# A change to a kernel

A Trainium2 kernel in raw Bass. Each change is traced through the code before it is run; then its result is given, and at the end why.

## The inputs

From the reference program:

~~~python
kernel_name = 'mk_flamingo_gated_d1_seqx_r4_3bbf6c'
~~~

The reference program's inputs, by name, type and shape:

~~~text
x: float32 [16, 256, 256]
ctx_1024: float32 [16, 256, 256]
g_xattn: float32 [1]
g_ffn: float32 [1]
L0_xattn_Wq: float32 [256, 256]
L0_xattn_bq: float32 [256]
L0_xattn_Wk: float32 [256, 256]
L0_xattn_bk: float32 [256]
L0_xattn_Wv: float32 [256, 256]
L0_xattn_bv: float32 [256]
L0_xattn_Wo: float32 [256, 256]
L0_xattn_bo: float32 [256]
L0_ffn_w_router: float32 [256, 8]
L0_ffn_w1: float32 [8, 256, 512]
L0_ffn_w3: float32 [8, 256, 512]
L0_ffn_w2: float32 [8, 512, 256]
L0_ffn_ws1: float32 [256, 512]
L0_ffn_ws3: float32 [256, 512]
L0_ffn_ws2: float32 [512, 256]
~~~

## The kernel

This version passes the check below. Parts that the changes do not touch are left out, as marked.

~~~python
from contextlib import ExitStack
import numpy as np
import concourse.bass as bass
from concourse import mybir
F32 = mybir.dt.float32
F32R = mybir.dt.float32r
I32 = mybir.dt.int32
U32 = mybir.dt.uint32
ALU = mybir.AluOpType
ACT = mybir.ActivationFunctionType
AX = mybir.AxisListType.X
P = 128
NB, L, E = 16, 256, 256
H, D = 16, 16
NX, HID = 8, 512
TC = L // P
# ... lines 17 to 19 left out
R = 3
# ... lines 21 to 25 left out
PAIRS = H // 2
# ... lines 27 to 29 left out
WP = 3
# ... lines 31 to 33 left out
REG = NTOK + 2 * TR
# ... lines 35 to 40 left out
SHARED = 2
# ... lines 42 to 44 left out
NST = NTOK // P
NS = NTOK // TR
XW = E + 1
# ... lines 48 to 54 left out
C_PAD = C_MH + 1
C_T2 = C_PAD + 1
C_T3 = C_T2 + NST
CW = C_T3 + NST
# ... lines 59 to 76 left out
def moved(e, sem, value):
    if isinstance(value, int) and value <= 0:
        return
    e.wait_ge(sem, value)
class Batch:
    def __init__(self, b):
        self.b = b
        self.slot = b % R
        self.turn = b // R
        self.v_slot = b % RV
        self.x_slot = b % RX
        self.c_slot = b % RC
    def n(self, per=1, k=0):
        return self.b * per + k
def build(nc, x, ctxT, gates, wT, bqk, bv, bo, wr, wall, cst, out):
    with ExitStack() as keep:
        def sem(name):
            return keep.enter_context(nc.semaphore(name))
        def sb(stack, name, shape, dt=F32):
            return stack.enter_context(nc.sbuf_tensor(name, shape, dt))
        qk_d = nc.dram_tensor("qk_d", (R, 8, P, L), F32, kind="Internal").ap()
        xs_d = nc.dram_tensor("xs_d", (NX * REG, XW), F32, kind="Internal").ap()
        yd = nc.dram_tensor("y_d", (2 * NTOK + P, E), F32, kind="Internal").ap()
        xT_d = nc.dram_tensor("xT_d", (NB, P, EC * L), F32, kind="Internal").ap()
        x2_d = nc.dram_tensor("x2_d", (NB, P, TC * E), F32, kind="Internal").ap()
        K = sb(keep, "consts", [P, CW])
        ident = K[:, C_ID:C_ID + P]
# ... lines 104 to 110 left out
        tab = sb(keep, "table", [1, TW], I32)
# ... lines 112 to 115 left out
        with ExitStack() as a:
            wt_h = sb(a, "wt_h", [P, 3, EC, E], F32R)
            wt_l = sb(a, "wt_l", [P, 3, EC, E], F32R)
            bqk_s = sb(a, "bqk_s", [P, 4])
            bv_s = sb(a, "bv_s", [P, EC, P])
            c_s = sb(a, "c_s", [P, EC, L])
            xn_s = sb(a, "xn_s", [P, TC, E])
            xnT_h = sb(a, "xnT_h", [P, EC, L], F32R)
            xnT_l = sb(a, "xnT_l", [P, EC, L], F32R)
            c_h = [sb(a, f"c_h{i}", [P, EC, L], F32R) for i in range(RC)]
            c_l = [sb(a, f"c_l{i}", [P, EC, L], F32R) for i in range(RC)]
            qk_s = sb(a, "qk_s", [P, 8, L], F32R)
            q4 = [sb(a, f"q4_{i}", [P, H // 2, L], F32R) for i in range(R)]
            k4 = [sb(a, f"k4_{i}", [P, H // 2, L], F32R) for i in range(R)]
            x_s = [sb(a, f"x_{i}", [P, TC, E]) for i in range(RX)]
# ... lines 131 to 134 left out
            mx = [sb(a, f"row_max_{i}", [P, TC, H]) for i in range(R)]
            mT = sb(a, "minus_max_T", [H, L], F32R)
            wo_h = sb(a, "wo_h", [P, EC, E], F32R)
            wo_l = sb(a, "wo_l", [P, EC, E], F32R)
            gbo = sb(a, "gated_bo", [P, E])
            wr_s = sb(a, "wr_s", [P, EC, NX])
            bst2 = sb(a, "bn_st2", [P, TC, 6])
            bmv2 = sb(a, "bn_mv2", [P, TC, 2])
            rstd2 = sb(a, "rstd2", [P, TC])
            pT = sb(a, "probs_T", [P, 8, TC * L])
            wt_raw = pT[:, 0:4, :]
            oT_s = [sb(a, f"oT_{i}", [P, 4, L]) for i in range(2)]
            rsum = sb(a, "rsum", [P, TC, H])
            o_s = sb(a, "o_s", [P, TC, E])
            oT_h = sb(a, "oT_h", [P, EC, L], F32R)
            oT_l = sb(a, "oT_l", [P, EC, L], F32R)
            x2_s = sb(a, "x2_s", [P, TC, E])
            xn2_s = [sb(a, f"xn2_{i}", [P, TC, XW]) for i in range(R)]
            xn2T = sb(a, "xn2T", [P, EC, L])
            m8 = sb(a, "logits_sorted", [P, TC, NX])
            top = sb(a, "logits_order", [P, TC, NX], U32)
            lgd = [sb(a, f"logits_less_max{i}", [P, TC, NX]) for i in range(R)]
            ex = [sb(a, f"router_exp{i}", [P, TC, NX]) for i in range(R)]
            oh = sb(a, "one_hot", [P, TC, 2, NX])
            msk = sb(a, "mask", [P, TC, NX])
            pr = sb(a, "products", [P, TC, 2, NX])
            ssum = sb(a, "score_sum", [P, TC])
# ... lines 162 to 168 stand in the diff
            xg_l = sb(m, "xg_l", [P, EC, TR], F32R)
            sg = sb(m, "sg", [P, FC, TR])
            gg = sb(m, "gg", [P, FC, TR])
            gT_h = sb(m, "gT_h", [P, FC, TR], F32R)
            gT_l = sb(m, "gT_l", [P, FC, TR], F32R)
            ysh = sb(m, "y_shared", [P, EARLY, TS * E])
# ... lines 175 to 181 left out
            yg = sb(m, "y_pairs", [P, NB, TS, 2, E])
            x2a = sb(m, "x2_all", [P, NB, TS * E])
            xg = sb(m, "xg", [P, TS, XW])
            y_s = sb(m, "y_s", [P, TS, E])
            go = sb(m, "go", [P, 2])
            to = sb(m, "y_rows", [P, TS], I32)
            dlt = sb(m, "list_shift", [P, NX])
            o_o = [sb(m, f"oo_{i}", [P, TS, E]) for i in range(2)]
# ... lines 190 to 199 left out
        SS = keep.enter_context(nc.psum_tensor("bank_ss", [P, 1024], F32))
        SM = keep.enter_context(nc.psum_tensor("bank_sm", [P, 1024], F32))
        bank = [SS[:, 0:512], SS[:, 512:1024], SM[:, 0:512], SM[:, 512:1024]]
        bank += [keep.enter_context(nc.psum_tensor(f"bank{i}", [P, 512], F32)) for i in range(4, 8)]
        T2, T0, T1 = bank[5], bank[6], bank[7]
        OT = [bank[4][:, 0:L], bank[4][:, L:2 * L]]
        mT_p, lg_p, rk_p = T0[0:H, 0:L], T1[:, 0:TC * NX], T2[:, 0:TC * NX]
        rk_tail = bank[4][:, 0:TC * NX]
        psX, psY, psH1, psH3 = bank[4], bank[5], bank[2:4], bank[0:2]
        k_in = sem("k_in"); wt_in = [sem(f"wt_in{w}") for w in range(4)]; wth_ok = sem("wth_ok"); wtl_ok = sem("wtl_ok"); few_in = sem("few_in")
        zero_ok = sem("zero_ok"); q_zero = sem("q_zero"); k_init = sem("k_init"); v_init = sem("v_init"); gate_ok = sem("gate_ok"); bo_ps = sem("bo_ps"); gbo_ok = sem("gbo_ok")
        x_in = sem("x_in"); c_in = sem("c_in")
        var1_ok = sem("var1_ok"); rstd1_ok = sem("rstd1_ok"); var2_ok = sem("var2_ok"); rstd2_ok = sem("rstd2_ok")
        xn_ok = sem("xn_ok"); xc_ok = sem("xc_ok"); xnT_ps = sem("xnT_ps"); xnTh_ok = sem("xnTh_ok"); xnTl_ok = sem("xnTl_ok")
        ch_ok = sem("ch_ok"); cl_ok = sem("cl_ok")
        q_ps = sem("q_ps"); qh_ok = sem("qh_ok"); ql_ok = sem("ql_ok")
        k_ps = sem("k_ps"); kh_ok = sem("kh_ok"); kl_ok = sem("kl_ok")
        v_ps = sem("v_ps"); vr_ok = sem("vr_ok");
        qk_st = [sem(f"qk_st{side}") for side in "qk"]; stk = [sem(f"stk{i}") for i in range(R)]
        sm_ps = sem("sm_ps"); mx_ok = sem("mx_ok"); mT_ps = sem("mT_ps"); mT_ok = sem("mT_ok")
        mrow = sem("mrow")
        ss_ps = sem("ss_ps"); exp_ok = sem("exp_ok"); pv_ps = sem("pv_ps"); ot_ok = sem("ot_ok")
        oq_ps = sem("oq_ps"); o_ok = sem("o_ok"); oT_ps = sem("oT_ps"); oTh_ok = sem("oTh_ok")
        oTl_ok = sem("oTl_ok"); op_ps = sem("op_ps"); xb_ok = sem("xb_ok")
        x2_ok = sem("x2_ok"); xn2_ok = sem("xn2_ok"); x2_st = sem("x2_st"); xT_st = sem("xT_st")
        xn2T_ps = sem("xn2T_ps"); xn2T_ok = sem("xn2T_ok"); lg_ps = sem("lg_ps"); lgc_ok = sem("lgc_ok"); pos_ok = sem("pos_ok"); lgd_ok = sem("lgd_ok")
        ex_ok = sem("ex_ok"); oh_ok = sem("oh_ok"); rk_ps = sem("rk_ps"); slot_ok = sem("slot_ok")
        sc_done = sem("sc_done"); acc_ok = sem("acc_ok")
        chain = sem("chain")
        cnt_ps = sem("cnt_ps"); tab_ok = sem("tab_ok"); ends_ok = sem("ends_ok"); z_first = sem("z_first"); z_done = sem("z_done"); z_pool = sem("z_pool");
        w_in = [sem(f"w_in{i}") for i in range(WP)]; w_used = sem("w_used"); w_ok = sem("w_ok")
        xg_in = sem("xg_in"); xs_in = [sem(f"xs_in{i}") for i in range(2)]; xt_ps = sem("xt_ps"); xh_ok = sem("xh_ok"); xl_ok = sem("xl_ok")
        h1_ps = sem("h1_ps"); h3_ps = sem("h3_ps"); sg_ok = sem("sg_ok"); g_ok = sem("g_ok")
        gh_ok = sem("gh_ok"); gl_ok = sem("gl_ok"); w2_ps = sem("w2_ps")
        y_ok = sem("y_ok"); y_st = sem("y_st"); to_in = sem("to_in"); go_ok = sem("go_ok"); tok_ok = sem("tok_ok"); x2_in = sem("x2_in")
        yg_in = [sem(f"yg_in{i}") for i in range(NB)]
        spare_ok = sem("spare_ok"); mix_ok = sem("mix_ok"); o_st = [sem(f"o_st{i}") for i in range(2)]
        block = keep.enter_context(nc.Block())
        def iterations(e, one):
            for i in range(-AHEAD, NB):
# ... lines 240 to 245 stand in the diff
            return rows_d[bass.ds(first, n), :].rearrange("(t p) d -> p t d", p=P)
        def clear_behind(e, lists, done):
            for k in lists:
                z = e.value_load(tab[0:1, T_Z + k:T_Z + k + 1], min_val=0, max_val=NX * REG - 2 * TR)
                e.dma_start(xs_d[bass.ds(z, 2 * TR), :].rearrange("(t p) d -> p t d", p=P),
# ... lines 251 to 254 left out
        def part(i):
            return slice(i * WSZ // WP, (i + 1) * WSZ // WP)
        def stage(i, ahead):
            return Batch(i + ahead) if 0 <= i + ahead < NB else None
        @block.sync
        def _(sp):
            def load_x(n):
                moved(sp, var1_ok, n.n())
                sp.dma_start(x_s[n.x_slot][:, :, :], x[bass.ds(n.b, 1)].rearrange("b (t p) d -> p (b t) d", p=P)).then_inc(x_in, 16)
            def load_c(n):
                sp.dma_start(c_s[:, :, :], ctxT[bass.ds(n.b, 1)].rearrange("b (c p) t -> p (b c) t", p=P)).then_inc(c_in, 16)
# ... lines 266 to 268 left out
            load_x(Batch(0))
            sp.dma_start(K[:, :], cst).then_inc(k_in, 16)
            load_c(Batch(0))
# ... lines 272 to 278 left out
            def half_out(A, side):
                if A.b > 0:
                    sp.wait_ge(qk_st[side], A.n(16))
                for done in ((qh_ok, ql_ok), (kh_ok, kl_ok))[side]:
                    sp.wait_ge(done, A.n(1, 1))
# ... lines 284 to 289 stand in the diff
                    for first, terms, half in (((0, 1, 1), (1, 2, 0)), ((0, 2, 0), (2, 1, 1)))[side]:
                        c8 = 4 * side + 2 * half
                        rows = qk_d[F.slot, c8:c8 + 2].rearrange("c p t -> (c p) t")
                        rows = rows.rearrange("(s q d) t -> q d s t", q=2, d=D)[par]
                        for term in range(first, first + terms):
                            r0 = ROWS * par + D * term
                            dst = (q4, k4)[side][F.slot][r0:r0 + D, :, :]
                            sp.dma_start(dst.bitcast(F32), rows).then_inc(stk[F.slot], 16)
            def one(i):
                X, Eb, A, F, C, S2, S3 = (stage(i, k) for k in (5, 4, 3, 2, 0, -2, -3))
                if C:
                    sp.wait_ge(mT_ok, C.n(1, 1))
                    for par in range(2):
                        row = ROWS * par + MROW
                        sp.dma_start(q4[C.slot][row:row + 1, :, :].bitcast(F32), mT[8 * par:8 * par + 8, :].bitcast(F32)).then_inc(mrow, 16)
                if Eb:
                    moved(sp, ch_ok, Eb.n())
                    moved(sp, cl_ok, Eb.n())
                    if not among_first(Eb, 1):
                        load_c(Eb)
# ... lines 310 to 322 stand in the diff
                    load_x(X)
                if A:
                    half_out(A, 0)
                if i == NB - 2:
                    load_shared(0)
                    load_shared(1)
            def load_shared(j, done=None):
                moved(sp, xl_ok, j - 1 if done is None else done)
# ... lines 331 to 335 left out
            def store_x2(b):
                sp.wait_ge(x2_ok, b.n(1, 1))
                moved(sp, x2_st, b.n(16))
                sp.dma_start(x2_d[b.b], x2_s[:, :, :].rearrange("p t d -> p (t d)")).then_inc(x2_st, 16)
            iterations(sp, one)
            store_turned(Batch(NB - 3))
            load_shared(2)
            store_x2(Batch(NB - 2))
            store_turned(Batch(NB - 2))
            load_shared(3)
            store_x2(Batch(NB - 1))
            load_shared(4)
            store_turned(Batch(NB - 1))
            load_shared(5)
            sp.wait_ge(ends_ok, 1)
            clear_behind(sp, (0,), z_first)
            sp.wait_ge(sc_done, NB * 64)
            sp.wait_ge(z_first, 16)
            sp.dma_start(xg[:, :, :], parts(xs_d, 0, TR)).then_inc(xg_in, 16)
            clear_behind(sp, (2, 4, 6), z_done)
            sp.wait_ge(xt_ps, EARLY + 1)
            sp.dma_start(xg[:, :, :], parts(xs_d, TR, TR)).then_inc(xg_in, 16)
            sp.wait_ge(tab_ok, 1)
            total = sp.value_load(tab[0:1, T_N:T_N + 1], min_val=2 * NX, max_val=NT)
            sp.wait_ge(z_done, 16 * 3)
            sp.wait_ge(z_pool, 16 * 4)
            def tile_row(u):
                return sp.value_load(tab[0:1, bass.ds(u, 1)], min_val=0, max_val=NX * REG - TR)
            def load_routed(u):
                r = tile_row(u)
                sp.wait_ge(xt_ps, u + EARLY)
                sp.dma_start(xg[:, :, :], parts(xs_d, r, TR)).then_inc(xg_in, 16)
            def load_rows(u):
                r = tile_row(u)
                moved(sp, y_st, u * 32)
                sp.dma_start(to[:, :].unsqueeze(2), parts(xs_d, r, TR)[:, :, E:XW].bitcast(I32), allow_slow_non_contiguous=True).then_inc(to_in, 16)
# ... lines 372 to 396 left out
        def _(pe):
# ... lines 398 to 407 left out
            def weights(batch, w):
                if among_first(batch, 1):
# ... lines 410 to 425 left out
            def up1(g, p):
                pe.wait_ge(xl_ok, g + 1)
                moved(pe, sg_ok, g)
                half_up(p, psH1, 0, h1_ps)
            def up3(g, p):
                moved(pe, g_ok, g)
                half_up(p, psH3, W3O, h3_ps)
            def down(g, p):
                pe.wait_ge(gl_ok, g + 1)
                pe.wait_ge(y_ok, g + 1)
                for t in range(TS):
                    r = three(psY[:, t * E:(t + 1) * E], lambda k: (gT_h[:, k, t * P:(t + 1) * P], gT_l[:, k, t * P:(t + 1) * P]),
                              lambda k: (w_h[p][:, W2O + k * E:W2O + (k + 1) * E],
                                         w_l[p][:, W2O + k * E:W2O + (k + 1) * E]), FC)
                r.then_inc(w2_ps, 1)
# ... lines 441 to 462 stand in the diff
            def values(V, g):
                if g == 0:
                    if among_first(V, RV):
                        pe.wait_ge(v_init, V.b + 1)
                    pe.wait_ge(vr_ok, V.n(1, 1))
                pe.wait_ge(exp_ok, V.n(PAIRS, 2 * g + 2))
                moved(pe, ot_ok, V.n(4, g))
                for kc in range(TC):
                    for i in range(4):
                        h = 4 * g + i
                        r = pe.matmul(OT[g % 2][PVW * i:PVW * (i + 1), :], v_s[V.v_slot][:, kc, h, :],
                                      pT[:, h % 8, kc * L:(kc + 1) * L], start=kc == 0, stop=kc == TC - 1)
                r.then_inc(pv_ps, 1)
            def transposes(bnk, src, done):
                for ic in range(EC):
                    for t in range(TC):
                        r = pe.transpose(bnk[:, ic * L + t * P:ic * L + (t + 1) * P],
# ... lines 480 to 487 left out
            def project(bnk, w, oc, src_h, src_l, done):
                three(bnk[:, oc * L:(oc + 1) * L],
                      lambda k: (wt_h[:, w, k, oc * P:(oc + 1) * P], wt_l[:, w, k, oc * P:(oc + 1) * P]),
                      lambda k: (src_h[:, k, :], src_l[:, k, :]), EC).then_inc(done, 1)
            def project_rows(bnk, t, src_h, src_l, high, rest, done):
                three(bnk[:, t * E:(t + 1) * E],
# ... lines 494 to 503 left out
            def turn_norm(S2):
                pe.wait_ge(xn2_ok, S2.n(1, 1))
                pe.wait_ge(x2_ok, S2.n(1, 1))
                transposes(T1, xn2_s[S2.slot][:, :, 0:E], xn2T_ps)
            def logits(S3):
                if among_first(S3, 1):
# ... lines 510 to 516 left out
            def rank(S3, at):
                pe.wait_ge(oh_ok, S3.n(1, 1))
                moved(pe, acc_ok, S3.n())
                ones, upper = K[:, C_ONE:C_ONE + P], K[:, C_UP:C_UP + P]
# ... lines 521 to 523 left out
            def one(i):
                A, B, C, S, S2, S3 = (stage(i, k) for k in (3, 1, 0, -1, -2, -3))
                for p in range(PAIRS):
                    V, pv = late_pair(C, S, p)
# ... lines 528 to 531 left out
                    if p == 0 and C:
                        pe.wait_ge(mx_ok, C.n(PAIRS, PAIRS))
                        if S2:
                            pe.wait_ge(oTl_ok, S2.n(1, 1))
                        else:
                            moved(pe, xnTl_ok, min(NB, C.n(1, 3)))
                        for qc in range(TC):
                            r = pe.transpose(mT_p[:, qc * P:(qc + 1) * P], mx[C.slot][:, qc, :], ident)
                        r.then_inc(mT_ps, 1)
                    if p == 0 and S:
                        values(S, 2)
                    if p == 1 and S3:
                        logits(S3)
                    if p == 1 and A:
                        pe.wait_ge(cl_ok, A.n(1, 1))
                        moved(pe, vr_ok, A.n())
# ... lines 548 to 550 left out
                    if p == 2 and S:
                        values(S, 3)
                    if p == 2 and A:
# ... lines 554 to 558 left out
                        else:
                            moved(pe, xnTl_ok, A.n())
# ... lines 561 to 571 left out
                    if p == 4 and C:
                        values(C, 0)
                    if p == 5 and S:
# ... lines 575 to 580 left out
                        if among_first(S, 1):
# ... lines 582 to 593 left out
                    if p == 6 and C:
                        values(C, 1)
                    if p == 6 and S:
                        turn_out(S)
                    if p == 7 and A:
                        weights(A, 2)
# ... lines 600 to 606 stand in the diff
                            r = pe.matmul(T1[:, 0:E], bv_s[:, k, :], wt_raw[:, 3, k * E:(k + 1) * E], start=k == 0, stop=k == EC - 1)
                        r.then_inc(bo_ps, 1)
                    if p == 7 and S2:
                        if S:
                            pe.wait_ge(o_ok, S.n(1, 1))
                        turn_norm(S2)
# ... lines 613 to 632 stand in the diff
            up1(1, SHARED)
            logits(x14)
            pe.wait_ge(lgc_ok, x14.n(1, 1))
            project_out(x15)
            rank(x14, rk_tail)
            up3(1, SHARED)
            pe.wait_ge(vr_ok, NB)
            pe.wait_ge(pos_ok, NB - 3)
            down(0, SHARED)
            turn_norm(x15)
            up1(2, SHARED)
            logits(x15)
            up3(2, SHARED)
            rank(x15, rk_tail)
            down(1, SHARED)
            pe.wait_ge(acc_ok, NB)
            pe.matmul(T0[:, 0:NX], K[:, C_ONE:C_ONE + P], acc[:, 0, :], start=True, stop=True).then_inc(cnt_ps, 1)
            for g in range(3, EARLY):
                up1(g, SHARED)
                if g == EARLY - 1:
                    transpose_x(EARLY)
                up3(g, SHARED)
                down(g - 1, SHARED)
            def tile(g, p, before, routed=True):
                up1(g, p)
# ... lines 658 to 661 left out
            def value(column, k, least, most):
                return pe.value_load(tab[0:1, bass.ds(k + column, 1)], min_val=least, max_val=most)
            def expert(k, p, before, tb, ends):
                pe.wait_ge(w_ok, k * WP + 2 * WP)
# ... lines 666 to 671 left out
            expert(0, 0, SHARED, EARLY, 1)
# ... lines 673 to 677 left out
            tile(end, SHARED, 1, routed=False)
            with pe.Fori(end + 1, end + (NB - EARLY)) as g:
                tile(g, SHARED, SHARED, routed=False)
            down(end + (NB - 1 - EARLY), SHARED)
        @block.scalar
        def _(act):
            act.sem_inc(y_ok, 1)
            def clear_q(i):
                act.activation(q4[i][:, :, :], zero[:, 0:E].unsqueeze(1).to_broadcast([P, H // 2, L]), ACT.Copy).then_inc(q_zero, 1)
# ... lines 687 to 692 left out
            act.activation(gate[:, :], gt[:, :], ACT.Tanh).then_inc(gate_ok, 1)
            def probs(V, pv):
                if pv == 0 and among_first(V, 1):
                    act.wait_ge(wtl_ok, 4)
                    act.wait_ge(bo_ps, 1)
# ... lines 698 to 704 stand in the diff
                    moved(act, oq_ps, V.n(2, -2))
                    act.activation(oT_s[V.b % 2][:, g, :], OT[g % 2], ACT.Copy).then_inc(ot_ok, 1)
            def from_bank(dst, bnk, ps, b, used, count, done):
                act.wait_ge(ps, b.n(1, 1))
                moved(act, used, count)
# ... lines 710 to 712 left out
            def norm_out(S3):
                moved(act, xT_st, S3.n(16))
                from_bank(xn2T, T1, xn2T_ps, S3, lg_ps, S3.n(), xn2T_ok)
            def router_exp(S3):
                act.wait_ge(lgd_ok, S3.n(1, 1))
                act.activation(ex[S3.slot][:, :, :], lgd[S3.slot][:, :, :], ACT.Exp).then_inc(ex_ok, 1)
            def one(i):
                Eb, A, F, C, S, S3 = (stage(i, k) for k in (4, 3, 2, 0, -1, -3))
                def q_or_k(side, bnk, ps, oc):
                    if oc == 0:
                        act.wait_ge(ps, A.n(2, 2))
                        moved(act, qk_st[side], A.n(16))
                    for half in range(2):
                        dst = qk_s[:, 4 * side + 2 * half + oc, :]
                        r = act.activation(dst.bitcast(F32) if half else dst, bnk[:, oc * L:(oc + 1) * L], ACT.Identity,
                                           bias=bqk_s[:, 2 * side + oc:2 * side + oc + 1])
                    if oc == EC - 1:
                        r.then_inc((qh_ok, kh_ok)[side], 1)
                def before(p):
                    if p == 0 and F:
                        act.wait_ge(v_ps, F.n(2, 2))
                        moved(act, pv_ps, F.n(4, -4 * (RV - 1)))
                        act.activation(v_s[F.v_slot][:, :, :, 0:D], T2[:, :].rearrange("p (t h d) -> p t h d", t=TC, h=H),
                                       ACT.Copy).then_inc(vr_ok, 1)
                    if p == 0 and C:
                        act.wait_ge(mT_ps, C.n(1, 1))
                        moved(act, mrow, C.n(32))
                        act.activation(mT[:, :], mT_p, ACT.Copy, scale=-1.0).then_inc(mT_ok, 1)
# ... lines 741 to 756 left out
                def behind(p):
# ... lines 758 to 761 left out
                    if p == 4 and Eb:
                        act.wait_ge(c_in, Eb.n(16, 16))
                        moved(act, v_ps, Eb.n(2, -2 * (RC - 1)))
                        act.activation(c_h[Eb.c_slot][:, :, :], c_s[:, :, :], ACT.Copy).then_inc(ch_ok, 1)
# ... lines 766 to 775 left out
                for p in range(PAIRS):
                    before(p)
                    V, pv = late_pair(C, S, p)
# ... lines 779 to 809 left out
            x13, x14, x15 = (Batch(NB - k) for k in (3, 2, 1))
# ... lines 811 to 869 left out
        def _(v):
# ... lines 871 to 885 left out
            mark(v.tensor_copy(zero[:, E:E + 1].bitcast(I32), K[:, C_PAD:C_PAD + 1]))
            def clear_k(i):
                v.tensor_copy(k4[i][:, :, :], K[:, C_MROW:C_MROW + 1].unsqueeze(2).to_broadcast([P, H // 2, L])).then_inc(k_init, 1)
            def clear_v(i):
                v.memset(v_s[i][:, :, :, D:D + 1], 1.0)
                v.memset(v_s[i][:, :, :, D + 1:PVW], 0.0).then_inc(v_init, 1)
# ... lines 892 to 900 left out
            def out_bias():
                v.wait_ge(bo_ps, 1)
                v.wait_ge(few_in, 80)
                link(v.tensor_tensor(gbo[:, :], T1[:, 0:E], gbo[:, :], ALU.add))
# ... lines 905 to 918 left out
            def add_eps(mv, done):
                settle()
                v.tensor_scalar(mv[:, :, 1], mv[:, :, 1], 1e-5, None, ALU.add).then_inc(done, 1)
            def row_max(B, p):
                v.wait_ge(sm_ps, B.n(PAIRS, p + 1))
# ... lines 924 to 930 stand in the diff
                    r = v.max(m8[:, t, :], lg_p[:, t * NX:(t + 1) * NX])
                link(r)
                for t in range(TC):
                    r = v.max_index(top[:, t, :], m8[:, t, :], lg_p[:, t * NX:(t + 1) * NX])
                r.then_inc(lgc_ok, 1)
                moved(v, ex_ok, S3.n(1, 1 - R))
                v.tensor_tensor(lgd[S3.slot][:, :, :], m8[:, :, :], m8[:, :, 0:1].to_broadcast([P, TC, NX]), ALU.subtract).then_inc(lgd_ok, 1)
            def masks(S3):
                v.wait_ge(lgc_ok, S3.n(1, 1))
                link(v.tensor_tensor(oh[:, :, :, :],
                                     K[:, C_TI:C_TI + NX].unsqueeze(1).unsqueeze(1).to_broadcast([P, TC, 2, NX]),
                                     top[:, :, 0:2].unsqueeze(3).to_broadcast([P, TC, 2, NX]), ALU.is_equal))
                link(v.tensor_tensor(msk[:, :, :], oh[:, :, 0, :], oh[:, :, 1, :], ALU.add))
                v.tensor_tensor(acc[:, 1, :], acc[:, 0, :], msk[:, 0, :], ALU.add).then_inc(oh_ok, 1)
            def positions(S3, at):
                v.wait_ge(rk_ps, S3.n(1, 1))
                v.tensor_tensor(pos[:, :, :], at.rearrange("p (t e) -> p t e", t=TC),
                                K[:, C_EB:C_EB + NX].unsqueeze(1).to_broadcast([P, TC, NX]), ALU.add).then_inc(pos_ok, 1)
                v.wait_ge(pos_ok, S3.n(1, 1))
                mark(v.tensor_tensor(pr[:, :, :, :], oh[:, :, :, :], pos[:, :, :].unsqueeze(2).to_broadcast([P, TC, 2, NX]), ALU.mult))
# ... lines 951 to 958 stand in the diff
                link(v.tensor_reduce(ssum[:, :], ex[S3.slot][:, :, :], AX, ALU.add))
                mark(v.reciprocal(rec[:, :], ssum[:, :]))
            def score_weights(S3):
                settle()
                v.scalar_tensor_tensor(wts[:, S3.n(TC):S3.n(TC, TC), :], ex[S3.slot][:, :, 0:2], gsc[:, 1:2],
                                       rec[:, :].unsqueeze(2).to_broadcast([P, TC, 2]), ALU.mult, ALU.mult)
            def residual(S2):
                v.wait_ge(op_ps, S2.n(2, 2))
                v.wait_ge(xb_ok, S2.n(1, 1))
                moved(v, x2_st, S2.n(16))
# ... lines 969 to 973 left out
            def residual_variance(S2):
                mean_and_variance(bst2, bmv2)
                add_eps(bmv2, var2_ok)
            def norm(S2):
                v.wait_ge(rstd2_ok, S2.n(1, 1))
                for t in range(TC):
                    r = v.tensor_scalar(xn2_s[S2.slot][:, t, 0:E], x2_s[:, t, :], bmv2[:, t, 0:1], rstd2[:, t:t + 1], ALU.subtract, ALU.mult)
                r.then_inc(xn2_ok, 1)
            def divide(S):
                v.wait_ge(oq_ps, S.n(2, 2))
                moved(v, oT_ps, S.n())
                for qc, bnk in enumerate((T0, T1)):
                    r = v.reciprocal(rsum[:, qc, :], bnk[:, :].rearrange("p (h w) -> p h w", w=PVW)[:, :, D])
                link(r)
                for qc, bnk in enumerate((T0, T1)):
                    r = v.tensor_tensor(o_s[:, qc, :].rearrange("p (h d) -> p h d", d=D),
                                        bnk[:, :].rearrange("p (h w) -> p h w", w=PVW)[:, :, 0:D],
                                        rsum[:, qc, :].unsqueeze(2).to_broadcast([P, H, D]), ALU.mult)
# ... lines 992 to 995 left out
            def one(i):
                Eb, A, B, S, S2, S3 = (stage(i, k) for k in (4, 3, 1, -1, -2, -3))
# ... lines 998 to 1008 left out
                def behind(p):
                    if p == 0 and Eb:
                        v.wait_ge(x_in, Eb.n(16, 16))
                        stats(x_s[Eb.x_slot], bst)
                    if p == 1 and Eb:
                        moved(v, xn_ok, Eb.n())
# ... lines 1015 to 1031 left out
                    if i == NB - 1 and p in (0, 1, 3):
                        n = (0, 1, None, 2)[p]
                        v.wait_ge(w_used, n + 1)
                        v.tensor_tensor(w_l0[:, part(n)], wraw[:, part(n)], w_h0[:, part(n)].bitcast(F32), ALU.subtract).then_inc(w_ok, 1)
                    if i == NB - 1 and p == 2:
                        x_low_shared(0, 0)
                for p in range(PAIRS):
                    before(p)
                    if B:
                        row_max(B, p)
                    behind(p)
                if Eb and Eb.b == 0:
                    weights_low()
                if Eb and among_first(Eb, R):
                    clear_k(Eb.b)
                if Eb and Eb.b == 0:
# ... lines 1048 to 1054 stand in the diff
                low(xg_l[:, :, :], xsT[j % 2][:, :, :], xg_h[:, :, :]).then_inc(xl_ok, 1)
            def x_low_routed(g):
                v.wait_ge(xh_ok, g + 1)
                low(xg_l[:, :, :], psX[:, :].rearrange("p (c t) -> p c t", c=EC), xg_h[:, :, :]).then_inc(xl_ok, 1)
            def gated(g):
                v.wait_ge(sg_ok, g + 1)
                v.wait_ge(h3_ps, g + 1)
                moved(v, gl_ok, g)
# ... lines 1063 to 1070 left out
            x13, x14, x15 = (Batch(NB - k) for k in (3, 2, 1))
            best_two(x13)
            masks(x13)
            residual(x14)
            residual_stats(x14)
            positions(x13, rk_tail)
            residual_variance(x14)
            list_slots(x13)
            divide(x15)
            norm(x14)
            x_low_shared(1, 1)
            out_low(x15)
            gated(0)
            best_two(x14)
            masks(x14)
            residual(x15)
            residual_stats(x15)
            residual_variance(x15)
            positions(x14, rk_tail)
            list_slots(x14)
            g_low(0)
            x_low_shared(2, 2)
            norm(x15)
            gated(1)
            g_low(1)
            best_two(x15)
            masks(x15)
            positions(x15, rk_tail)
            list_slots(x15)
# ... lines 1100 to 1103 left out
            link(v.tensor_tensor(tabf[:, T_Z:T_Z + NX], cnt[:, :], K[:, C_EB:C_EB + NX], ALU.add))
# ... lines 1105 to 1108 left out
            link(v.tensor_tensor(tge[:, :, :], cnt[:, :].unsqueeze(2).to_broadcast([P, NX, NTHR]),
                                 K[:, C_THR:C_THR + NTHR].unsqueeze(1).to_broadcast([P, NX, NTHR]), ALU.is_gt))
            link(v.tensor_reduce(ntl[:, :], tge[:, :, :], AX, ALU.add))
            link(v.tensor_scalar(ntl[:, :], ntl[:, :], 2.0, None, ALU.max))
            before = K[:, C_TRI:C_TRI + NX * NX].rearrange("p (e j) -> p e j", e=NX)
            link(v.tensor_tensor(tpe[:, :, :], before, ntl[:, :].unsqueeze(1).to_broadcast([P, NX, NX]), ALU.mult))
            link(v.tensor_reduce(tend[:, :], tpe[:, :, :], AX, ALU.add))
# ... lines 1116 to 1159 left out
            def mix(b):
# ... lines 1161 to 1163 left out
                for t in range(TS):
                    r = v.scalar_tensor_tensor(yg[:, b, t, 0, :], yg[:, b, t, 0, :], wts[:, TS * b + t, 0:1],
                                               x2a[:, b, t * E:(t + 1) * E], ALU.mult, ALU.add)
                link(r)
                moved(v, o_st[b % 2], (b // 2) * 16)
# ... lines 1169 to 1195 left out
        def _(po):
            def load_w(k, i):
                moved(po, w_ok, (k - 1) * WP + i + 1)
                po.dma_start(wraw[:, part(i)], wall[WALL[k]][:, part(i)]).then_inc(w_in[i], 16)
            def cut(k, p, tiles=None, which=range(WP)):
                for i in which:
                    po.wait_ge(w_in[i], 16 * (k + 1))
                    if tiles is not None and i == 0:
                        po.wait_ge(w2_ps, tiles)
                    po.tensor_copy(w_h[p][:, part(i)], wraw[:, part(i)]).then_inc(w_used, 1)
                    po.wait_ge(w_used, k * WP + i + 1)
                    po.tensor_tensor(w_l[p][:, part(i)], wraw[:, part(i)], w_h[p][:, part(i)].bitcast(F32), ALU.subtract).then_inc(w_ok, 1)
                    if k < NX:
                        load_w(k + 1, i)
            def carry(n):
                po.wait_ge(spare_ok, n + 1)
                po.tensor_tensor(spare_p[:, 1:2], spare_p[:, 0:1], spare_p[:, 0:1], ALU.add).then_inc(spare_ok, 1)
# ... lines 1213 to 1215 left out
            def root(mv, rs, asked, b, done):
                po.wait_ge(asked, b.n(1, 1))
                po.tensor_tensor(rs[:, :], mv[:, :, 1], K[:, C_MH:C_MH + 1].to_broadcast([P, TC]), ALU.pow).then_inc(done, 1)
            def add_bias(S2):
                if among_first(S2, 1):
# ... lines 1221 to 1242 stand in the diff
                    po.tensor_tensor(rest, rest.bitcast(F32), high.bitcast(F32), ALU.subtract).then_inc(done, 1)
                if S2:
# ... lines 1245 to 1250 stand in the diff
                    po.tensor_tensor(xn_s[:, :, :], x_s[Eb.x_slot][:, :, :], bmv[:, :, 0:1].to_broadcast([P, TC, E]), ALU.subtract).then_inc(xc_ok, 1)
# ... lines 1252 to 1282 stand in the diff
            clear_behind(po, (1, 3, 5, 7), z_pool)
            po.wait_ge(tab_ok, 1)
            cut(2, 1)
            po.wait_ge(x2_st, NB * 16)
            po.dma_start(x2a[:, :, :], x2_d.rearrange("b p d -> p b d")).then_inc(x2_in, 16)
            def scatter_y(g):
                po.wait_ge(to_in, g * 16 + 16)
                po.wait_ge(y_ok, g + 2)
                po.wait_ge(go_ok, g)
                po.tensor_tensor(go[:, 1:2], go[:, 0:1], go[:, 0:1], ALU.add).then_inc(go_ok, 1)
                for t in range(TS):
                    po.indirect_dma_start(
                        out=yd, out_offset=bass.IndirectOffsetOnAxis(ap=to[:, t:t + 1].bitcast(U32), axis=0),
                        in_=y_s[:, t, :], in_offset=None).then_inc(y_st, 16)
            po.sem_inc(go_ok, EARLY - 1)
            po.memset(go[:, :], 0.0).then_inc(go_ok, 1)
            for e in range(NX):
# ... lines 1300 to 1302 left out
                if more:
                    cut(e + 2, (e + 1) % 2, tb, which=(0, 1))
                scatter_y(tb)
                if more:
                    cut(e + 2, (e + 1) % 2, which=(2,))
# ... lines 1308 to 1315 left out
def kernel(**inputs):
# ... lines 1317 to 1329 left out
    wall = _np.stack([_np.concatenate([chunks(m).reshape(P_, -1) for m in e], axis=1) for e in experts])
# ... lines 1331 to 1345 left out
    o = nc.dram_tensor("out", (NTOK, E), _mybir.dt.float32, kind="ExternalOutput").ap()
# ... lines 1347 to 1349 left out
~~~

## The check

Each version is built for the chip and then run in the instruction-level simulator with its race detector on. The run must end, and the outputs must be finite and agree with the reference within bounds. A version can fail by a data race, a semaphore race, a deadlock, NaN or inf, wrong values, a read of memory that it has not written, or a refusal by the build. The simulator fills memory that was never written with NaN and refuses most reads of bytes that still belong to an earlier tile. The race detector takes semaphore waits and drains, with what follows from them, as order. Queue order serves between TensorE's matmuls and transposes, except in the row-tile case below; on another engine it does not order a compute instruction's write after an earlier compute instruction's read, whatever the distance. It also counts as data races, when nothing orders them, two engines on one PSUM bank and 32-partition quadrant, reads included; two matmuls from different row tiles of one tiling mode into one bank and quadrant; and two Pool instructions in which different Q7 cores both read or both write the same 16 partitions, the cores being counted from each operand's start partition. A wait on an engine's compute instruction covers its earlier compute instructions. Most reads of SBUF or PSUM bytes last written under another tensor's name are refused, padding included.

## Change 1, to the kernel above

~~~diff
--- before.py
+++ after.py
@@ -162,7 +162,7 @@
             rec = sb(a, "score_rec", [P, TC])
             pos = sb(a, "list_pos", [P, TC, NX])
             slot = sb(a, "slot_f", [P, TC, 2])
-            slot_i = sb(a, "slot_i", [P, TC, 2], I32)
+            slot_i = [sb(a, f"slot_i{i}", [P, TC, 2], I32) for i in range(2)]
         with ExitStack() as m:
             xsT = [sb(m, f"xsT_{i}", [P, EC, TR]) for i in range(2)]
             xg_h = sb(m, "xg_h", [P, EC, TR], F32R)
@@ -240,6 +240,10 @@
                 one(i)
         def among_first(batch, n):
             return batch.b < n
+        def exp_bank(b, pv):
+            return SM if b == NB - 1 and pv % 2 or b == NB - 2 and pv == PAIRS - 1 else SS
+        def max_bank(b, p):
+            return SS if b == 0 and p % 2 else SM
         def late_pair(C, S, p):
             return (S, PAIRS - LATE + p) if p < LATE else (C, p - LATE)
         def parts(rows_d, first, n):
@@ -284,6 +288,7 @@
                 sp.dma_start(qk_d[A.slot, 4 * side:4 * side + 4].rearrange("c p t -> p c t"),
                              qk_s[:, 4 * side:4 * side + 4, :].bitcast(F32)).then_inc(qk_st[side], 16)
             def terms_in(F, side):
+                sp.wait_ge(qk_st[side], F.n(16, 16))
                 if among_first(F, R):
                     sp.wait_ge((q_zero, k_init)[side], F.b + 1)
                 for par in range(2):
@@ -310,13 +315,14 @@
                 if S3:
                     store_turned(S3)
                 if F:
-                    sp.wait_ge(qk_st[1], F.n(16, 16))
-                    sp.wait_ge(qk_st[0], F.n(16, 16))
                     moved(sp, ss_ps, F.n(PAIRS, -(R - 1) * PAIRS))
-                    terms_in(F, 1)
+                    if not among_first(F, R):
+                        terms_in(F, 1)
                     terms_in(F, 0)
                 if A:
                     half_out(A, 1)
+                    if among_first(A, R):
+                        terms_in(A, 1)
                 if S2:
                     store_x2(S2)
                 if X:
@@ -441,22 +447,22 @@
             def scores_to_exp(V, pv):
                 if pv == 0:
                     pe.wait_ge(mrow, V.n(32, 32))
-                moved(pe, exp_ok, V.n(PAIRS, pv))
+                moved(pe, exp_ok, V.n(PAIRS, pv - (V.b * PAIRS + pv > (NB - 1) * PAIRS - 2)))
                 for half in range(TC):
                     for par in range(2):
                         own = slice(ROWS * par, ROWS * par + ROWS)
-                        r = pe.matmul(SS[:, par * 512 + half * L:par * 512 + (half + 1) * L],
+                        r = pe.matmul(exp_bank(V.b, pv)[:, par * 512 + half * L:par * 512 + (half + 1) * L],
                                       k4[V.slot][own, pv, half * P:(half + 1) * P], q4[V.slot][own, pv, :],
                                       start=True, stop=True)
                 r.then_inc(ss_ps, 1)
             def scores_to_max(B, p):
                 if p == 0:
                     pe.wait_ge(stk[B.slot], B.turn * 192 + 192)
-                moved(pe, mx_ok, B.n(PAIRS, p))
+                moved(pe, mx_ok, B.n(PAIRS, p - among_first(B, 1)))
                 for half in range(TC):
                     for par in range(2):
                         own = slice(ROWS * par, ROWS * par + 3 * D)
-                        r = pe.matmul(SM[:, par * 512 + half * L:par * 512 + (half + 1) * L],
+                        r = pe.matmul(max_bank(B.b, p)[:, par * 512 + half * L:par * 512 + (half + 1) * L],
                                       q4[B.slot][own, p, half * P:(half + 1) * P], k4[B.slot][own, p, :],
                                       start=True, stop=True)
                 r.then_inc(sm_ps, 1)
@@ -600,7 +606,7 @@
                         pe.wait_ge(qh_ok, A.n(1, 1))
                         for t in range(TC):
                             project_rows(T2, t, c_h[A.c_slot], c_l[A.c_slot], wt_h[:, 2], wt_l[:, 2], v_ps)
-                    if p == 7 and A and A.b == 0:
+                    if p == 7 and A and A.b == 1:
                         pe.wait_ge(few_in, 80)
                         pe.wait_ge(wt_in[3], 16)
                         for k in range(EC):
@@ -613,20 +619,19 @@
             iterations(pe, one)
             x13, x14, x15 = (Batch(NB - k) for k in (3, 2, 1))
             scores_to_exp(x15, PAIRS - 2)
+            scores_to_exp(x15, PAIRS - 1)
             values(x15, 2)
-            pe.wait_ge(w_ok, WP)
-            pe.wait_ge(mx_ok, NB * PAIRS)
-            up1(0, SHARED)
-            scores_to_exp(x15, PAIRS - 1)
             logits(x13)
-            values(x15, 3)
             pe.wait_ge(lgc_ok, x13.n(1, 1))
             project_out(x14)
+            values(x15, 3)
+            pe.wait_ge(w_ok, WP)
+            pe.wait_ge(exp_ok, NB * PAIRS)
+            up1(0, SHARED)
             pe.wait_ge(ot_ok, x15.n(4, 4))
             rank(x13, rk_tail)
             pe.wait_ge(x2_ok, x14.n(1, 1))
             attention_rows(x15)
-            pe.wait_ge(exp_ok, NB * PAIRS)
             up3(0, SHARED)
             turn_out(x15)
             turn_norm(x14)
@@ -698,7 +703,7 @@
                 act.wait_ge(ss_ps, V.n(PAIRS, pv + 1))
                 moved(act, pv_ps, V.n(4, pv // 2 - 1))
                 act.activation(pT[:, 2 * (pv % 4):2 * (pv % 4) + 2, :].rearrange("p h t -> p (h t)"),
-                               SS[:, :], ACT.Exp, scale=D ** -0.5).then_inc(exp_ok, 1)
+                               exp_bank(V.b, pv)[:, :], ACT.Exp, scale=D ** -0.5).then_inc(exp_ok, 1)
             def head_out(V, g):
                 if V:
                     act.wait_ge(pv_ps, V.n(4, g + 1))
@@ -924,7 +929,7 @@
                 if p == 0:
                     moved(v, mT_ps, B.n(1, 1 - R))
                 v.tensor_reduce(mx[B.slot][:, :, :].rearrange("p t (r q) -> p r t q", r=2)[:, :, :, p],
-                                SM[:, :].rearrange("p (r t k) -> p r t k", r=2, t=TC), AX, ALU.max).then_inc(mx_ok, 1)
+                                max_bank(B.b, p)[:, :].rearrange("p (r t k) -> p r t k", r=2, t=TC), AX, ALU.max).then_inc(mx_ok, 1)
             def best_two(S3):
                 v.wait_ge(lg_ps, S3.n(1, 1))
                 for t in range(TC):
@@ -951,8 +956,8 @@
             def list_slots(S3):
                 settle()
                 link(v.tensor_reduce(slot[:, :, :], pr[:, :, :, :], AX, ALU.add))
-                moved(v, sc_done, S3.n(64))
-                v.tensor_copy(slot_i[:, :, :], slot[:, :, :]).then_inc(slot_ok, 1)
+                moved(v, sc_done, S3.n(64, -64))
+                v.tensor_copy(slot_i[S3.b % 2][:, :, :], slot[:, :, :]).then_inc(slot_ok, 1)
                 v.tensor_tensor(acc[:, 0, :], acc[:, 1, :], msk[:, 1, :], ALU.add).then_inc(acc_ok, 1)
             def score_sum(S3):
                 v.wait_ge(ex_ok, S3.n(1, 1))
@@ -1048,7 +1053,7 @@
                     scale_gates()
                 if Eb and among_first(Eb, RV):
                     clear_v(Eb.b)
-                if A and A.b == 0:
+                if A and A.b == 1:
                     out_bias()
             def x_low_shared(j, g):
                 v.wait_ge(xh_ok, g + 1)
@@ -1221,22 +1226,21 @@
                     po.wait_ge(gbo_ok, 1)
                 xr = x_s[S2.x_slot]
                 po.tensor_tensor(xr[:, :, :], xr[:, :, :], gbo[:, :].unsqueeze(1).to_broadcast([P, TC, E]), ALU.add).then_inc(xb_ok, 1)
-            def scatter(S3):
-                for k in range(2):
-                    if k == 0:
-                        po.wait_ge(slot_ok, S3.n(1, 1))
-                    else:
-                        po.wait_ge(sc_done, S3.n(64, 32))
-                    own = (C_T2, C_T3)[k] + S3.n(TC)
-                    po.tensor_copy(xn2_s[S3.slot][:, :, E].bitcast(I32), K[:, own:own + TC]).then_inc(tok_ok, 1)
-                    po.wait_ge(tok_ok, S3.n(2, k + 1))
-                    carry(S3.n(2, k))
-                    for t in range(TC):
-                        po.indirect_dma_start(
-                            out=xs_d, out_offset=bass.IndirectOffsetOnAxis(ap=slot_i[:, t, k:k + 1].bitcast(U32), axis=0),
-                            in_=xn2_s[S3.slot][:, t, :], in_offset=None).then_inc(sc_done, 16)
+            def scatter(S3, k):
+                if k == 0:
+                    po.wait_ge(slot_ok, S3.n(1, 1))
+                else:
+                    po.wait_ge(sc_done, S3.n(64, 32))
+                own = (C_T2, C_T3)[k] + S3.n(TC)
+                po.tensor_copy(xn2_s[S3.slot][:, :, E].bitcast(I32), K[:, own:own + TC]).then_inc(tok_ok, 1)
+                po.wait_ge(tok_ok, S3.n(2, k + 1))
+                carry(S3.n(2, k))
+                for t in range(TC):
+                    po.indirect_dma_start(
+                        out=xs_d, out_offset=bass.IndirectOffsetOnAxis(ap=slot_i[S3.b % 2][:, t, k:k + 1].bitcast(U32), axis=0),
+                        in_=xn2_s[S3.slot][:, t, :], in_offset=None).then_inc(sc_done, 16)
             def one(i):
-                Eb, A, S2, S3 = (stage(i, k) for k in (4, 3, -2, -3))
+                Eb, A, S2, S3, S4 = (stage(i, k) for k in (4, 3, -2, -3, -4))
                 def leave_low(side, high_ok, done):
                     po.wait_ge(high_ok, A.n(1, 1))
                     high, rest = (qk_s[:, 4 * side + 2 * half:4 * side + 2 * half + 2, :] for half in range(2))
@@ -1245,6 +1249,8 @@
                     add_bias(S2)
                 if A:
                     leave_low(1, kh_ok, kl_ok)
+                if S4:
+                    scatter(S4, 1)
                 if Eb:
                     root(bmv, rstd, var1_ok, Eb, rstd1_ok)
                     moved(po, xnT_ps, Eb.n())
@@ -1252,31 +1258,41 @@
                     po.wait_ge(rstd1_ok, Eb.n(1, 1))
                     po.wait_ge(xc_ok, Eb.n(1, 1))
                     po.tensor_tensor(xn_s[:, :, :], xn_s[:, :, :], rstd[:, :].unsqueeze(2).to_broadcast([P, TC, E]), ALU.mult).then_inc(xn_ok, 1)
+                    if A and among_first(A, 1):
+                        leave_low(0, qh_ok, ql_ok)
                     po.wait_ge(ch_ok, Eb.n(1, 1))
                     po.tensor_tensor(c_l[Eb.c_slot][:, :, :], c_s[:, :, :], c_h[Eb.c_slot][:, :, :].bitcast(F32), ALU.subtract).then_inc(cl_ok, 1)
                 if S2:
                     root(bmv2, rstd2, var2_ok, S2, rstd2_ok)
-                if A:
+                if A and not among_first(A, 1):
                     leave_low(0, qh_ok, ql_ok)
+                if i == NB - 1:
+                    for n in range(WP):
+                        load_w(1, n)
                 if S3:
-                    scatter(S3)
-                if Eb and Eb.b == 1:
+                    scatter(S3, 0)
+                if Eb and Eb.b == NB // 2:
                     for n in range(WP):
                         load_w(0, n)
             iterations(po, one)
             x13, x14, x15 = (Batch(NB - k) for k in (3, 2, 1))
+            scatter(Batch(NB - 4), 1)
             add_bias(x14)
             add_bias(x15)
-            for n in range(WP):
-                load_w(1, n)
-            root(bmv2, rstd2, var2_ok, x14, rstd2_ok)
-            scatter(x13)
-            root(bmv2, rstd2, var2_ok, x15, rstd2_ok)
-            scatter(x14)
+            po.wait_ge(oh_ok, x13.n(1, 1))
             po.wait_ge(exp_ok, NB * PAIRS)
             po.wait_ge(mx_ok, NB * PAIRS)
-            cut(1, 0, which=(0, 1))
-            scatter(x15)
+            cut(1, 0, which=(0,))
+            root(bmv2, rstd2, var2_ok, x14, rstd2_ok)
+            scatter(x13, 0)
+            scatter(x13, 1)
+            po.wait_ge(oh_ok, x14.n(1, 1))
+            cut(1, 0, which=(1,))
+            root(bmv2, rstd2, var2_ok, x15, rstd2_ok)
+            scatter(x14, 0)
+            scatter(x14, 1)
+            scatter(x15, 0)
+            scatter(x15, 1)
             cut(1, 0, which=(2,))
             po.wait_ge(ends_ok, 1)
             po.wait_ge(sc_done, NB * 64)
~~~

### Trace

1. Hunks in order.
 - `slot_i` becomes two buffers of [P, 2, 2] I32.
 - `exp_bank` and `max_bank` choose SS or SM.
 - `terms_in` gains the `qk_st[side]` wait, and the k side of the first R batches moves to right after `half_out(A, 1)`.
 - The two score functions use the chosen bank and looser waits.
 - `bo_ps` and `out_bias` move from A.b == 0 to A.b == 1.
 - The TensorE tail is reordered.
 - The exp and row_max readers follow the bank choice.
 - `list_slots` waits `sc_done` at 64 less and writes `slot_i[b % 2]`.
 - `scatter` is split by k, with k=1 one trip later; `leave_low(0)` moves for batch 0; `load_w(0)` and `load_w(1)` move; the Pool tail is reordered.

2. Early k terms. `terms_in(A, 1)` runs for batches 0, 1, 2 at i = -3, -2, -1. It waits `qk_st[1]` at 16, 32, 48, and `half_out` has waited the earlier store each time, so only one store can meet it. `k_init` for b comes from `clear_k(Eb.b)` one trip earlier. Each side issues 2*(1+2) = 6 DMAs, so `stk[slot]` gets 12*16 = 192, which matches `B.turn * 192 + 192`. Batch 3 reuses slot 0 at i=1 behind `ss_ps` >= 8. This closes.

3. Banks at the start. Batch 0: p=0 SM, p=1 SS with no wait, p=2 SM after `mx_ok` >= 1, p=3 SS after `mx_ok` >= 2. Could `scores_to_exp(0, 0)`, whose wait value is 0, overwrite SS while row_max(0, 7) reads it? At i=0, p=0, the queue has `pe.wait_ge(mx_ok, C.n(PAIRS, PAIRS))`, that is 8, before that pair is late enough to start. Batch 1 on SM waits `mx_ok` >= 8. The two row tiles of each pair write separate 512-column banks. No conflict.

4. Banks at the end. Pair indices: 118 (14,6) is on SS and waits `exp_ok` 118; 119 (14,7) is on SM and waits 118; 120 on SS waits 119; 121 on SM waits 120; 127 on SM waits 126. Each wait but that of 119, the first exp on SM, covers the same bank's previous user. The first SM exp follows the wait `mx_ok` >= 128 at i=15, provided pair (14,7) is at p=1, as the two leftover pairs of x15 imply. `probs` takes the same bank through `exp_bank`. ScalarE's reads therefore match.

5. TensorE tail. `up1(0)` writes SM and `up3(0)` SS, both now behind `exp_ok` >= 128; the removed `mx_ok` wait follows from that chain. `values(x15, 3)` keeps its own `exp_ok` and `ot_ok` waits. The ScalarE tail, which would have to issue its last exp before anything needing `h1_ps`, is left out.

6. The bias move: `out_bias` at i=-2 still precedes `add_bias` of batch 0 at i=2, and `probs(0, 0)` waits `bo_ps` before pT covers `wt_raw`. `leave_low(0)` for batch 0 waits only `qh_ok`; nothing printed makes that depend on `cl_ok` of batch 1. The T1 users between are left out.

7. Weights. `load_w(0)` has a non-positive wait and merely starts later. `load_w(1, n)` at i=15 waits `w_ok` 1, 2, 3, given by VectorE at p = 0, 1, 3 of that trip. Does VectorE need a later Pool scatter first? `list_slots(12)` asks `sc_done` >= 704, that is batches 0 to 10, and scatter(11, 1) already precedes. It does not block.

8. `slot_i` reuse. `list_slots(b)` writes the buffer of batch b-2 and waits `moved(v, sc_done, S3.n(64, -64))` = 64(b-1). In totals that means all of batches 0 to b-2. The buffer parity agrees, and in the tail norm(14) follows list_slots(13), whose total names batches 0 to 11, the previous user of that xn2 slot being 11.

9. Which increments can meet that value? Pool's order is ... (b-2,0), (b-2,1), (b-1,0), (b-1,1) ... For b=5: the wait is 256. At trip i=7 Pool issues scatter(3, 1) and then scatter(4, 0); list_slots(5) comes at i=8. Before scatter(3, 1), its own wait `sc_done` >= 3*64+32 = 224 settles everything earlier. Then scatter(3, 1) brings 32 and scatter(4, 0) another 32. So 256 can be reached by the 32 of (3,1), by the 32 of (4,0), or by a mixture.

10. Is (4,0) held until (3,1) has landed? Its branch is `po.wait_ge(slot_ok, S3.n(1, 1))`, and slot_ok 5 comes from list_slots(4), which waited only `sc_done` >= 192. `tok_ok` and `carry` count Pool compute instructions, not DMA completions. Work between them (`root`, `leave_low`, `c_l`) waits on other engines' compute. None names `sc_done`.

11. Does the shared queue order them? The Trainium skill's DMA page says that DMAs on one engine and queue are not ordered in their completion, and that two in-flight DMAs sharing a semaphore can satisfy a wait before the earlier has landed. Before the change this could not happen: list_slots(b) waited for 64b, all that had been issued, before slot_ok let the next scatter start. Now 64 units can be in flight beyond 224 while the waiter asks for 32 of them.

12. Is the ambiguity later removed before list_slots(5)? scatter(4, 1) would wait 4*64+32 = 288, but it stands at i=8 and gives VectorE no printed signal that list_slots(5) requires first. The tail repeats it: list_slots(15) wants 896 while (13,1) and (14,0) can be open together. scatter k=1's own waits ask for the full issued total, so those stay exact.

13. Weighing. Bank choice, term order and tail waits close on printed lines. The fault met first is the `sc_done` wait in `list_slots`, which different DMA increments can meet from the first trips that have two scatters open (b=2, value 64). The consequent overwrite of `slot_i` or `xn2_s` under a live DMA is secondary. Forecast: a semaphore race, with some doubt about whether the detector treats one Pool queue's increments as ordered, and about the left-out tails.

Verdict before the run: it fails with a semaphore race (chance of passing: 36 in 100).

### Result

The version failed with a semaphore race.

~~~text
SemaphoreRace: DVE (I-7903) waits for semaphore $171 sc_done >= 64, which can be met by Pool (I-9387) (incremented it to 48), Pool (I-9390) (incremented it to 64) and also by Pool (I-9387) (incremented it to 48), Pool (I-9390) (incremented it to 64), Pool (I-9411) (incremented it to 80), Pool (I-9414) (incremented it to 96), Pool (I-9431) (incremented it to 128): on hardware the wait may pass after either.
~~~

## Trying a fix

Steps 9 to 13 found this fault. The message's wait of 64 is `list_slots` for batch 2: I-9387 and I-9390 are scatter (0,1), reaching 64; I-9411 and I-9414 are (1,0), reaching 96; I-9431 at 128 is in (1,1). Scatter k=0 must wait for every earlier scatter.

~~~diff
--- before.py
+++ after.py
@@ -1230,4 +1230,5 @@
                 if k == 0:
                     po.wait_ge(slot_ok, S3.n(1, 1))
+                    moved(po, sc_done, S3.n(64))
                 else:
                     po.wait_ge(sc_done, S3.n(64, 32))
~~~

Scatter (b,0) now starts after 64*b and (b,1) after 64*b+32, so every later increment follows the ones that `list_slots` counted, and its looser wait stays. Pool waits only for DMAs it has already issued, so no cycle arises and totals do not change. The remaining risk is a hidden data race: the order of `norm` after `list_slots` inside the loop, and the T1 users around `out_bias`, are left out. A pass is more likely than not. Chance of passing: 77 in 100.

The patched version passed the check.

The run confirms that `moved(po, sc_done, S3.n(64))` cures the fault in the simulator; the patched version was not run on a chip. It gives up the overlap of scatter (b-1,1) with (b,0), while `list_slots` keeps its looser wait. "Scatter k=0 must wait for every earlier scatter" is too strong: by the rule, a separate count for each k, with a wait for what was issued on that count before the next issue on it, would also do. The forecast's remarks on `norm` and T1 rested on left-out lines.

## Why change 1 failed

The Trainium skill's DMA page gives the rule: in-flight DMAs that share a semaphore can fill a wait early. Before the change, `moved(v, sc_done, S3.n(64))` asked for everything issued, and it stood ahead of the `slot_ok` increment that releases the next scatter. In the failing version a chip can release `slot_i[0]` before scatter (0,1) has landed; no run shown here demonstrates actual corruption.

The trace in hindsight. Steps 9 to 11 decided it and hold, and step 13 named the first case, b=2 with value 64.

The result settles step 13's doubt about the detector: Pool's queue order does not order the increments of its DMAs. The patched version keeps the bank choice, the early k terms, the bias move and the tail order of steps 2 to 7, so the doubts there close in the simulator. Steps 5 and 6 rested on left-out ScalarE tail lines and T1 users; step 4 inferred from the tail that two pairs are left over.

To carry over. When a change loosens a wait on a DMA semaphore so that a later DMA can start before the earlier one lands, check that every increment the wait does not count is ordered after the wait, or after the increments that the wait counts. If one is ordered after neither, the later DMA can wait for the counted ones before its issue, the full wait can be restored, or the DMAs can have separate counts, each with its own wait before the next issue on that count.
